# A change to a kernel

A Trainium2 kernel in raw Bass. Each change is traced through the code before it is run; then its result is given, and at the end why.

## The inputs

From the reference program:

~~~python
kernel_name = 'mk_flamingo_gated_d1_seqx_r4_57fc34'
~~~

The reference program's inputs, by name, type and shape:

~~~text
x: float32 [4, 512, 256]
ctx_2048: float32 [4, 512, 512]
mask_BxS2_ik0: int32 [4, 512]
g_xattn: float32 [1]
g_ffn: float32 [1]
L0_xattn_b: float32 [1]
L0_ffn_w_gate: int32 [768, 256]
L0_ffn_w_up: int32 [768, 256]
L0_ffn_w_down: int32 [256, 768]
~~~

## The kernel

This version passes the check below. Parts that the changes do not touch are left out, as marked.

~~~python
from contextlib import ExitStack
import concourse.bass as bass
from concourse import mybir
F32 = mybir.dt.float32
F16 = mybir.dt.float16
BF16 = mybir.dt.bfloat16
I32 = mybir.dt.int32
ALU = mybir.AluOpType
ACT = mybir.ActivationFunctionType
AX = mybir.AxisListType
P = 128
NH, DH = 8, 32
HG = P // DH
NG = NH // HG
NPART = 3
# ... lines 16 to 22 left out
SQUARES = 512
# ... lines 24 to 27 left out
WIDE = "wide_"
FILL_FROM = 1
ON_ACT = ((1, 1), (2, 0), (2, 1), (3, 0), (3, 1))
class Plan:
    def __init__(self, steps, n_early, early_banks, banks, emptied_by):
        self.emptied_by = emptied_by
        self.nth, self.of_kind, self.fill, self.who, self.rank = {}, {}, {}, [], []
        self.banks, self.before, last = [], [], {}
        for place, step in enumerate(steps):
# ... lines 37 to 41 left out
            if engine is not None:
                n = self.fill[step] = len(self.who)
                choice = early_banks if place < n_early else banks
                bank = choice[n % len(choice)]
# ... lines 46 to 50 left out
    def bank(self, step):
        return self.banks[self.fill[step]]
    def filled(self, step):
        return self.fill[step] + 1
    def emptied(self, step):
        n = self.fill[step]
        return self.emptied_by[self.who[n]], self.rank[n]
# ... lines 58 to 61 left out
        mine = [n for n, b in enumerate(self.banks) if b == bank]
# ... lines 63 to 65 left out
    if kind in ("mask_t", "k_stack", "flag_sum", "row_max", "attn_t", "k_block", "fill_t"):
        return "act" if kind == "k_stack" and step[1:] in ON_ACT else "dve"
    if kind in ("mask_rows", "max_t", "q_wide", "n_t"):
# ... lines 69 to 75 left out
def stats_of(which, r):
    first = r - r % 2
    return first if which == 1 and r in STATS_PAIRS.get((1, first), ()) else r
def halves_of(step):
    kind, which, r = step
# ... lines 81 to 83 left out
CODES = {"br": "bias_row", "mc": "mask_cast", "mt": "mask_t", "eb": "exp_bias", "fr": "fill_row", "ft": "fill_t",
         "wu": "warm_up", "wc": "w_cast", "wn": "w_turn", "sq": "squares", "ck": "check", "fs": "flag_sum",
         "ys": "y_scale", "sa": "stats1", "sb": "stats2", "na": "norm1", "nb": "norm2", "ha": "high1", "hb": "high2",
         "la": "low1", "lb": "low2", "du": "dup", "kp": "k_parts", "kr": "k_rest", "ks": "k_stack", "qs": "q_stack",
         "qn": "q_turn", "rm": "row_max", "mx": "max_t", "sc": "scores", "wo": "weigh_o", "wd": "weigh_d",
         "oc": "o_copy", "at": "attn_t", "nt": "n_t", "nn": "n_turn", "hi": "hidden", "pr": "product",
         "hs": "h_split", "do": "down", "fi": "finish", "jp": "jump"}
ORDER = {
    "sp": """
# ... lines 93 to 136 stand in the diff
    r, dot, i = (code[2:] or "0").partition(".")
    r, i = int(r), int(i or 0)
    b, half = divmod(r, 2)
    if name[-1] in "12" and name[:-1] in ("stats", "high", "low"):
        return name[:-1], int(name[-1]), r
    if name in ("q_stack", "attn_t"):
        return name, b, 2 * half + i
# ... lines 144 to 162 left out
def wide_steps(B, MT, NC):
    R = 2 * B
# ... lines 165 to 171 left out
        for half in range(2):
# ... lines 173 to 184 left out
def flamingo_block_kernel(nc, x, ctx, mask, g_xattn, g_ffn, attn_b, w_gate, w_up, w_down, out):
    B, S, D = x.shape
    SK = ctx.shape[1]
    HID = w_gate.shape[0]
    QT, NC, MT, KD = S // P, SK // P, HID // P, D // P
    LAST = NC - 1
    NT, R, SH = B * QT, 2 * B, S // 2
# ... lines 192 to 194 left out
    with stack:
        def sb(name, shape, dt):
            return stack.enter_context(nc.sbuf_tensor(name, shape, dt))
        def sem(name):
            return stack.enter_context(nc.semaphore(name))
        x_sb = sb("x_sb", [P, NT, D], F32)
        kv = sb("kv", [P, B, 2 * D], F32)
        kv_rest = sb("kv_rest", [P, LAST, 2 * D], F32)
        NLB = 4
        norm32 = sb("norm32", [P, NLB, 2, D], F32)
        norm16 = sb("norm16", [P, 2, 2, 2, D], F16)
        q_parts = sb("q_parts", [P, NLB, 2 * NH, 2, 2, DH], F16)
        k_parts = sb("k_parts", [P, 2, NH, 2, 2, DH], F16)
        q_stacks = sb("q_stacks", [P, B, QT, NH, P], F16)
# ... lines 209 to 215 stand in the diff
        w_d_t = sb("w_d_t", [P, KD, MT, P], F16)
        n_t16 = sb("n_t16", [P, 2, 2, 2 * KD, P], F16)
        NHB = 4
        tanh_h = sb("tanh_h", [P, 2, SH], F32)
# ... lines 220 to 231 stand in the diff
        neg_half = sb("neg_half", [P, 4], F32)
        gates = sb("gates", [P, 3], F32)
        tanh_g = sb("tanh_g", [P, 2], F32)
        y_scale = sb("y_scale", [P, 1], F32)
# ... lines 236 to 249 left out
        dump = kv_rest[:, 1:LAST, :].rearrange("p c d -> p (c d)").rearrange("p (b d) -> p b d", b=B)
        NZERO = B * NC + NSUMS
        checks = sb("checks", [P, NZERO + B], F32)
        verdict = sb("verdict", [1, 4], F32)
        wide_flag = sb("wide_flag", [1, 1], I32)
        max_c = sb("max_c", [P, QT, NH, NC], F32)
        neg_max = sb("neg_max", [P, QT, NH], F32)
# ... lines 257 to 263 stand in the diff
        neg_count = sb("neg_count", [1, NF], F32)
        share = sb("share", [1, NF], F32)
        fill_row = sb("fill_row", [P, NF, P], F16)
# ... lines 267 to 269 left out
        max_cols16 = sb("max_cols16", [P, QT, P], F16)
# ... lines 271 to 285 left out
        WORK, SCORES, O_BANK, HID_BANKS, Y_BANK = (0, 1), (2, 3), 4, (5, 6), 7
        def bank32(n):
            return ps[:, n, :]
# ... lines 289 to 294 left out
        def sums_at(wide):
            return bank32(HID_BANKS[0])[:, 0:SH] if wide else bank32(O_BANK)[:, SH:2 * SH]
        x_loaded = [sem(f"x_loaded{r}") for r in range(R)]
        kv_loaded = [sem(f"kv_loaded{b}") for b in range(B)]
        kv_rest_loaded = sem("kv_rest_loaded")
        mask_row_loaded, bias_row_ready = sem("mask_row_loaded"), sem("bias_row_ready")
        fill_row_ready = sem("fill_row_ready")
# ... lines 302 to 308 stand in the diff
        dve_done = sem("dve_done")
        mask_cast, bias_split = sem("mask_cast"), sem("bias_split")
        key_bias_ready, exp_bias_ready = sem("key_bias_ready"), sem("exp_bias_ready")
        checks_made, squares_summed = sem("checks_made"), sem("squares_summed")
        flag_ready = sem("flag_ready")
        k_high, k_low = sem("k_high"), sem("k_low")
        var_ready, rstd_ready = sem("var_ready"), sem("rstd_ready")
        normed1, normed2 = sem("normed1"), sem("normed2")
        norm_high, norm_low, q_doubled = sem("norm_high"), sem("norm_low"), sem("q_doubled")
        w_cast, w_wide_cast = sem("w_cast"), sem("w_wide_cast")
        work_filled = sem("work_filled")
# ... lines 320 to 330 stand in the diff
        stored = sem("stored")
        last_finished, last_stored = sem("last_finished"), sem("last_stored")
        narrow, steps, n_early = narrow_orders(NC)
        wide = wide_steps(B, MT, NC)
        plan = Plan(steps + wide, n_early, WORK + HID_BANKS, WORK, emptied_by)
# ... lines 336 to 338 left out
        def ln_slot(kind, which, r):
            pre = WIDE if kind.startswith(WIDE) else ""
            return norm_place[f"{pre}norm{which}", r] % NLB
        def norm_before(kind, which, r):
            pre = WIDE if kind.startswith(WIDE) else ""
# ... lines 344 to 352 left out
        def wait_norm_used(eng, kind, which, r):
            before = norm_before(kind, which, r)
# ... lines 355 to 361 left out
            elif w == 1:
                if (WIDE + "q_wide", p // 2, NG - 1) in plan.nth:
                    eng.wait_ge(work_filled, plan.filled((WIDE + "q_wide", p // 2, NG - 1)))
            else:
                eng.wait_ge(work_filled, plan.filled((WIDE + "n_t", p)))
# ... lines 367 to 381 left out
        def q_stack_out(step):
            _, b, qt = step
            return (q_stacks[:, b, qt, :, :],
                    bank16(plan.bank(step)).rearrange("p (h k) -> p h k", h=NH))
        def k_half_out(step):
            _, b, g = step
            return (k_stacks[:, b, g * HG:(g + 1) * HG, :],
                    bank32(plan.bank(step)).rearrange("p (h k) -> p h k", h=HG))
        def wide_weights_out(step):
            wh, part = divmod(step[1], 2)
            w, half = divmod(wh, 2)
            M2 = MT // 2
            got = bank32(plan.bank(step))[:, 0:M2 * P].rearrange("p (m k) -> p m k", m=M2)
# ... lines 395 to 406 left out
        def _(sp):
# ... lines 408 to 429 left out
            def run(steps):
                for step in steps:
# ... lines 432 to 456 left out
                    elif kind == "load":
# ... lines 458 to 460 left out
                        if b >= 1:
                            used = plan.nth[WIDE + "weigh_d", b - 1, 1, NG - 1, NC - 1]
                            sp.wait_ge(weighed, used + 1)
# ... lines 464 to 481 left out
            store_rows(R - 1, last_stored)
            sp.wait_ge(last_stored, 16)
            sp.wait_ge(stored, 16 * (R - 1))
# ... lines 485 to 505 stand in the diff
                for step in steps:
                    kind = step[0].removeprefix(WIDE)
                    if kind == "stats":
# ... lines 509 to 525 left out
                    elif kind == "norm2":
                        r = step[1]
                        slot = ln_slot(step[0], 2, r)
                        pre = step[0].replace("norm2", "stats")
                        pool.wait_ge(rstd_ready, plan.nth[pre, 2, r] + 1)
                        wait_norm_used(pool, step[0], 2, r)
                        for i in range(2):
                            ins = pool.tensor_scalar(norm32[:, slot, i, :], x_sb[:, 2 * r + i, :],
                                                     neg_mean[:, small(2, r), i:i + 1], rstd[:, small(2, r), i:i + 1],
                                                     ALU.add, ALU.mult)
# ... lines 536 to 538 left out
                        full, high, low = norm_parts(step)
                        pool.tensor_tensor(low, full, high, ALU.subtract).then_inc(norm_low, 1)
                    elif kind == "k_parts" and step[1]:
                        b = step[1]
# ... lines 543 to 554 stand in the diff
                        pool.wait_ge(h_high, n + 1)
                        pool.tensor_tensor(h16[:, r % 2, m, 1, :], h32[:, n % NHB, :], h16[:, r % 2, m, 0, :],
                                           ALU.subtract).then_inc(h_low, 1)
            mine = narrow["pool"]
# ... lines 559 to 567 left out
        def _(act):
            act.dma_start(mask_row[:, :, :], mask[:, LAST * P:SK].unsqueeze(0)).then_inc(mask_row_loaded, 16)
            act.dma_start(mask_raw[:, :], mask.rearrange("b (c k) -> (b c) k", k=P)).then_inc(mask_loaded, 16)
            act.wait_ge(pool_done, CONSTS)
            act.activation(max_sel16[:, :, :], head_rows[:, :].unsqueeze(2).to_broadcast((P, NH, P)), ACT.Copy
                           ).then_inc(selector_ready, 1)
            def run(steps):
                for step in steps:
                    kind, is_wide = step[0].removeprefix(WIDE), step[0].startswith(WIDE)
                    if kind == "high":
                        _, which, r = step
                        wait_normed(act, ("stats", which, r))
                        old = r - (NLB if which == 1 else 2)
                        if old >= 0:
                            if which == 2 and old in N_BY_DMA:
                                act.wait_ge(n_turned[old], 16)
                            elif which == 1 and old >= Q_BY_DMA:
                                act.wait_ge(q_turned[2 * old], 16)
                                act.wait_ge(q_turned[2 * old + 1], 16)
                            else:
                                act.wait_ge(work_filled, plan.filled(
                                    ("q_stack", old // 2, 2 * (old % 2) + 1) if which == 1 else ("n_t", old)))
                        full, high, _ = norm_parts(step)
                        act.activation(high, full, ACT.Copy).then_inc(norm_high, 1)
# ... lines 592 to 617 left out
                    elif kind == "squares":
# ... lines 619 to 621 left out
                        if i < NSUMS - 1:
                            w, part = divmod(i, MT * D // SQUARES)
# ... lines 624 to 633 left out
                    elif kind == "q_wide":
                        act.wait_ge(work_filled, plan.filled(step))
                        act.activation(q_wide[:, step[2], :], bank32(plan.bank(step)),
                                       ACT.Copy).then_inc(emptied_by["act"], 1)
                    elif kind == "max_t":
                        n = plan.nth[step]
                        act.wait_ge(work_filled, plan.filled(step))
                        if is_wide:
                            act.activation(max_rows[:, n % 2, :], bankb(plan.bank(step))[:, 0:SH],
                                           ACT.Copy).then_inc(emptied_by["act"], 1)
                        else:
                            act.activation(max_rows16[:, n % 2, :], bank16(plan.bank(step))[:, 0:SH],
                                           ACT.Copy).then_inc(emptied_by["act"], 1)
                    elif kind == "scores":
                        b, c, j = step[1], step[4], plan.nth[step]
                        act.wait_ge(scores_filled, j + 1)
                        act.wait_ge(key_bias_ready if is_wide else exp_bias_ready, 1)
                        if j >= NPB:
                            act.wait_ge(weighed, (j - NPB) // 2 + 1)
                        n = b * NC + c
# ... lines 654 to 683 stand in the diff
                        if r >= 2:
                            act.wait_ge(hid_filled, plan.nth[step[0].replace("n_t", "hidden"), r - 2, MT - 1] + 1)
                        if is_wide:
                            act.activation(n_t32[:, r % 2, :, :].rearrange("p k (t s) -> p k t s", t=2),
                                            bank32(plan.bank(step)).rearrange("p (k t s) -> p k t s", k=KD, t=2),
                                           ACT.Copy).then_inc(emptied_by["act"], 1)
                        else:
                            act.activation(n_t16[:, r % 2, :, :, :].rearrange("p t k s -> p k t s"),
                                            bank16(plan.bank(step)).rearrange("p (k t s) -> p k t s", k=2 * KD, t=2),
                                           ACT.Copy).then_inc(emptied_by["act"], 1)
# ... lines 694 to 700 left out
                    elif kind == "h_split":
                        _, r, m = step
# ... lines 703 to 706 left out
                        act.activation(h16[:, r % 2, m, 0, :], h32[:, n % NHB, :], ACT.Copy).then_inc(h_high, 1)
# ... lines 708 to 717 left out
        def _(dve):
            count = [0]
            def mine(ins):
                ins.then_inc(dve_done, 1)
                count[0] += 1
            def wait_mine():
                dve.wait_ge(dve_done, count[0])
# ... lines 725 to 763 left out
            def run(steps):
                for step in steps:
                    kind, is_wide = step[0].removeprefix(WIDE), step[0].startswith(WIDE)
                    if kind == "stats":
                        _, which, r = step
                        halves = halves_of(step)
                        if which == 1:
                            for h in halves:
# ... lines 772 to 778 stand in the diff
                        wait_mine()
                        for h in halves:
                            for i in range(2):
# ... lines 782 to 784 left out
                        if which == 2 or norm1_on_pool((step[0].replace("stats", "norm1"), r)):
                            mine(dve.tensor_scalar(neg_mean[:, at, :], mv[:, at, :, 0], -1.0, None, ALU.mult))
# ... lines 787 to 789 left out
                    elif kind == "norm1" and not norm1_on_pool(step):
                        r = step[1]
                        slot = ln_slot(step[0], 1, r)
                        dve.wait_ge(rstd_ready, plan.nth[step[0].replace("norm1", "stats"), 1, r] + 1)
# ... lines 794 to 796 left out
                        for i in range(2):
                            ins = dve.tensor_scalar(norm32[:, slot, i, :], x_sb[:, 2 * r + i, :],
                                                    mv[:, small(1, r), i, 0:1], rstd[:, small(1, r), i:i + 1],
                                                    ALU.subtract, ALU.mult)
                        ins.then_inc(normed1, 1)
                    elif kind == "dup":
                        r = step[1]
                        dve.wait_ge(norm_low, plan.nth["low", 1, r] + 1)
                        src, dst = (q_parts[:, r % NLB, :, a, :, :].rearrange("p h l d -> p h (l d)")
# ... lines 806 to 817 stand in the diff
                        mine(dve.reciprocal(share[:, :], neg_count[:, :]))
                        wait_mine()
                        dve.scalar_tensor_tensor(out=fill_row[0:1, :, :], in0=mask_row[:, FILL_FROM:B, :], scalar=1.0,
                                                 in1=share[:, :].unsqueeze(2).to_broadcast((1, NF, P)),
                                                 op0=ALU.subtract, op1=ALU.mult).then_inc(fill_row_ready, 1)
                    elif kind == "fill_t":
                        dve.wait_ge(work_filled, plan.filled(step))
                        dve.tensor_tensor(fillers[:, :, :],
                                          bank32(plan.bank(step))[:, 0:NF * P].rearrange("p (b k) -> p b k", b=NF),
                                          last_mask[:, FILL_FROM:B].unsqueeze(2).to_broadcast((P, NF, P)),
                                          ALU.mult).then_inc(emptied_by["dve"], 1)
# ... lines 829 to 842 left out
                    elif kind == "k_parts":
                        b = step[1]
                        dve.wait_ge(kv_loaded[b], 16)
                        full, high, _ = key_parts(b)
                        if b >= 2:
                            dve.wait_ge(work_filled, plan.filled(("k_stack", b - 2) if b - 2 < FILL_FROM else ("k_stack", b - 2, 1)))
# ... lines 849 to 891 left out
                    elif kind == "k_block":
                        _, b, c, g = step
# ... lines 894 to 898 left out
                        ins.then_inc(emptied_by["dve"], 1)
                    elif kind == "row_max":
                        _, b, c, qt, g = step
                        dve.wait_ge(work_filled, plan.filled(step))
                        h, first = 2 * b + qt // 2, qt % 2 == 0 and g == 0
# ... lines 904 to 908 left out
                        else:
                            if first and h == 0:
                                dve.wait_ge(zeros_written, 1)
                            if first and h >= 2:
                                dve.wait_ge(work_filled, plan.filled(("max_t", h - 2)))
                            dst = max_cols16[:, qt, g * HG:(g + 1) * HG]
                        dve.tensor_reduce(dst, bank32(plan.bank(step)).rearrange("p (h k) -> p h k", h=HG),
                                          AX.X, ALU.max, negate=not is_wide).then_inc(emptied_by["dve"], 1)
                    elif kind == "max_split":
# ... lines 918 to 920 left out
                        dve.wait_ge(*plan.emptied((row_max, b, LAST, 2 * (h % 2) + 1, NG - 1)))
                        before = plan.of_kind["max_t"][plan.nth[WIDE + "max_t", h] - 2]
                        dve.wait_ge(work_filled, plan.filled(before))
# ... lines 924 to 929 left out
                        wait_mine()
                        mine(dve.tensor_copy(max_parts[:, qts, 1, :], max_rest[:, qts, :]))
                        wait_mine()
# ... lines 933 to 953 stand in the diff
                        got = bank32(HID_BANKS[n % 2])
                        dve.wait_ge(tanh_done, n + 1)
                        mine(dve.scalar_tensor_tensor(out=gated[:, n % 2, :], in0=tanh_h[:, n % 2, :], scalar=1.0,
                                                      in1=got[:, 0:SH], op0=ALU.add, op1=ALU.mult))
                        wait_mine()
                        if is_wide:
# ... lines 960 to 966 left out
                        dve.scalar_tensor_tensor(out=dst, in0=got[:, SH:2 * SH],
                                                 scalar=0.5 * W_SCALE * W_SCALE * H_SHRINK, in1=gated[:, n % 2, :],
                                                 op0=ALU.mult, op1=ALU.mult).then_inc(h_made, 1)
# ... lines 970 to 993 left out
        def _(pe):
# ... lines 995 to 999 left out
            def open_work(step):
                last = plan.last_user(step)
# ... lines 1002 to 1004 left out
            def run(steps):
                for step in steps:
                    kind, is_wide = step[0].removeprefix(WIDE), step[0].startswith(WIDE)
                    of = lambda name: step[0].replace(kind, name)
# ... lines 1009 to 1029 left out
                    elif kind == "q_stack":
                        _, b, qt = step
# ... lines 1032 to 1061 left out
                    elif kind == "w_wide":
                        wh, part = divmod(step[1], 2)
                        w, half = divmod(wh, 2)
# ... lines 1065 to 1071 left out
                    elif kind == "q_wide":
                        _, b, g = step
# ... lines 1074 to 1080 left out
                    elif kind == "k_block":
                        _, b, c, g = step
# ... lines 1083 to 1087 left out
                    elif kind == "row_max":
                        _, b, c, qt, g = step
# ... lines 1090 to 1118 left out
                    elif kind == "max_t":
# ... lines 1120 to 1123 left out
                        else:
                            pe.wait_ge(*plan.emptied(("row_max", h // 2, LAST, 2 * (h % 2) + 1, NG - 1)))
# ... lines 1126 to 1131 left out
                        ins.then_inc(work_filled, 1)
                    elif kind == "scores":
                        _, b, half, g, c, pair = step
                        j = plan.nth[step]
                        if j == 0 or is_wide:
                            pe.wait_ge(selector_ready, 2 if is_wide else 1)
                        if j >= 2:
                            pe.wait_ge(exp_done, j - 1)
                        pe.wait_ge(*plan.emptied((of("max_t"), 2 * b + half)))
                        rows = plan.nth[of("max_t"), 2 * b + half] % 2
                        at = slice(half * SH, (half + 1) * SH)
                        for i in range(2):
# ... lines 1144 to 1151 left out
                            ins = pe.matmul(dst, (max_sel if is_wide else max_sel16)[:, h, :],
                                            (max_rows if is_wide else max_rows16)[:, rows, :], start=False, stop=True,
                                            skip_group_check=True)
                        ins.then_inc(scores_filled, 1)
                    elif kind in ("weigh_o", "weigh_d"):
                        _, b, half, g, c = step
                        values = kind == "weigh_o"
# ... lines 1159 to 1170 stand in the diff
                            pr = probs[:, (j0 + j // 2) % NPB, (j % 2) * SH:(j % 2 + 1) * SH]
                            if values:
                                ins = pe.matmul(bank32(O_BANK)[part, 0:SH],
                                                chunk_kv(b, c)[:, D + h * DH:D + (h + 1) * DH], pr,
# ... lines 1175 to 1194 stand in the diff
                    elif kind == "n_t":
                        r = step[1]
                        n = open_work(step)
                        if is_wide:
                            pe.wait_ge(normed2, plan.nth[of("norm2"), r] + 1)
# ... lines 1200 to 1213 left out
                        ins.then_inc(work_filled, 1)
                    elif kind == "hidden":
                        _, r, m = step
                        n = plan.nth[step]
                        if m == 0:
                            if not is_wide and r in N_BY_DMA:
                                pe.wait_ge(n_turned[r], 16)
                            else:
                                pe.wait_ge(*plan.emptied((of("n_t"), r)))
                            if r == 0:
                                if is_wide:
                                    for i in range(12):
                                        pe.wait_ge(*plan.emptied((of("w_wide"), i)))
                                    pe.wait_ge(o_copied, len(plan.of_kind["o_copy"]))
# ... lines 1228 to 1247 left out
                    elif kind == "down":
                        _, r, m = step
# ... lines 1250 to 1283 left out
_OUTS = [((4, 512, 256), 'float32')]
def kernel(**inputs):
# ... lines 1286 to 1300 left out
    got = tuple(r.results[0][f"out_{i}_dram"] for i in range(len(_OUTS)))
    return got[0]
~~~

## The check

Each version is built for the chip and then run in the instruction-level simulator with its race detector on. The run must end, and the outputs must be finite and agree with the reference within bounds. A version can fail by a data race, a semaphore race, a deadlock, NaN or inf, wrong values, a read of memory that it has not written, or a refusal by the build. The simulator fills memory that was never written with NaN and refuses most reads of bytes that still belong to an earlier tile.

## Change 1, to the kernel above

~~~diff
--- before.py
+++ after.py
@@ -93,44 +93,43 @@
         qn2 wn0 qn3 wn1 wn2 nn0 qn4 qn5 nn1 nn2 qn6 fi0 nn3 qn7 nn4 fi1 nn5 nn6 fi2 fi3 fi4 fi5 fi6 fi7""",
     "pe": """
         wu1 mt ft wu2 wu5 qs0.0 ks0 qs0.1 wu0 qs1.0 rm0.0 rm0.1 rm0.2 rm0.3 wu4 rm1.0 rm1.1 mx0 qs1.1 wu7 sc0.0 sc0.1
-        sc0.2 sc0.3 wo0.0 rm1.2 rm1.3 wo0.1 wd0.0 wd0.1 mx1 ks1.0 ks1.1 sc1.0 at0.0 at0.1 sc1.1 sc1.2 rm2.0 rm2.1 wo1.0
-        sc1.3 rm2.2 wu3 rm2.3 rm3.0 rm3.1 wo1.1 wd1.0 wd1.1 mx2 wu6 sc2.0 rm3.2 at1.0 sc2.1 rm3.3 at1.1 sc2.2 sc2.3
-        wo2.0 mx3 ks2.0 hi0.0 hi0.1 wo2.1 wd2.0 wd2.1 hi0.2 hi0.3 sc3.0 sc3.1 hi0.4 at2.0 hi0.5 at2.1 sc3.2 do0.0 hi1.0
-        hi1.1 wo3.0 sc3.3 ks2.1 hi1.2 rm4.0 rm4.1 hi1.3 wo3.1 wd3.0 wd3.1 hi1.4 rm4.2 do0.1 at3.0 hi1.5 rm4.3 do0.2
-        ks3.0 do0.3 mx4 do0.4 do0.5 sc4.0 at3.1 hi2.0 sc4.1 hi2.1 sc4.2 sc4.3 wo4.0 hi2.2 rm5.0 rm5.1 hi2.3 rm5.2 wo4.1
-        wd4.0 wd4.1 hi2.4 rm5.3 do1.0 do1.1 do1.2 at4.0 at4.1 hi2.5 mx5 hi3.0 ks3.1 sc5.0 hi3.1 sc5.1 do1.3 hi3.2 sc5.2
-        rm6.0 rm6.1 hi3.3 do1.4 do1.5 sc5.3 hi3.4 wo5.0 hi3.5 wo5.1 wd5.0 wd5.1 rm6.2 rm6.3 hi4.0 hi4.1 do2.0 do2.1
-        at5.0 mx6 hi4.2 sc6.0 sc6.1 rm7.0 rm7.1 hi4.3 hi4.4 at5.1 sc6.2 do2.2 rm7.2 rm7.3 do2.3 sc6.3 wo6.0 mx7 hi4.5
-        sc7.0 sc7.1 wo6.1 wd6.0 wd6.1 do2.4 sc7.2 sc7.3 at6.0 wo7.0 at6.1 do2.5 wo7.1 wd7.0 wd7.1 do3.0 fs hi5.0 hi5.1
-        at7.0 do3.1 at7.1 hi5.2 hi5.3 do3.2 do3.3 hi5.4 hi5.5 do3.4 do3.5 hi6.0 hi6.1 do4.0 do4.1 do4.2 hi6.2 hi6.3 nt7
-        do4.3 hi6.4 hi6.5 do4.4 do4.5 hi7.0 hi7.1 do5.0 do5.1 do5.2 hi7.2 do5.3 do5.4 do5.5 hi7.3 hi7.4 do6.0 do6.1
-        hi7.5 do6.2 do6.3 do6.4 do6.5 do7.0 do7.1 do7.2 do7.3 do7.4 do7.5""",
+        sc0.2 sc0.3 wo0.0 wd0.0 rm1.2 rm1.3 wo0.1 wd0.1 mx1 ks1.0 ks1.1 sc1.0 at0.0 at0.1 sc1.1 sc1.2 rm2.0 rm2.1
+        wo1.0 wd1.0 sc1.3 rm2.2 wu3 rm2.3 rm3.0 rm3.1 wo1.1 wd1.1 mx2 wu6 sc2.0 rm3.2 at1.0 sc2.1 rm3.3 at1.1 sc2.2
+        sc2.3 wo2.0 wd2.0 mx3 ks2.0 hi0.0 hi0.1 wo2.1 wd2.1 hi0.2 hi0.3 sc3.0 sc3.1 hi0.4 at2.0 hi0.5 at2.1 sc3.2
+        do0.0 hi1.0 hi1.1 wo3.0 wd3.0 sc3.3 ks2.1 hi1.2 rm4.0 rm4.1 hi1.3 wo3.1 wd3.1 hi1.4 rm4.2 do0.1 at3.0 hi1.5
+        rm4.3 do0.2 ks3.0 do0.3 mx4 do0.4 do0.5 sc4.0 at3.1 hi2.0 sc4.1 hi2.1 sc4.2 sc4.3 wo4.0 wd4.0 hi2.2 rm5.0
+        rm5.1 hi2.3 rm5.2 wo4.1 wd4.1 hi2.4 rm5.3 do1.0 do1.1 do1.2 at4.0 at4.1 hi2.5 mx5 hi3.0 ks3.1 sc5.0 hi3.1
+        sc5.1 do1.3 hi3.2 sc5.2 rm6.0 rm6.1 hi3.3 do1.4 do1.5 sc5.3 hi3.4 wo5.0 wd5.0 hi3.5 wo5.1 wd5.1 rm6.2 rm6.3
+        hi4.0 hi4.1 do2.0 do2.1 at5.0 mx6 hi4.2 sc6.0 sc6.1 rm7.0 rm7.1 hi4.3 hi4.4 at5.1 sc6.2 do2.2 rm7.2 rm7.3
+        do2.3 sc6.3 wo6.0 wd6.0 mx7 hi4.5 sc7.0 sc7.1 wo6.1 wd6.1 do2.4 sc7.2 sc7.3 at6.0 wo7.0 wd7.0 at6.1 do2.5
+        wo7.1 wd7.1 do3.0 fs hi5.0 hi5.1 at7.0 do3.1 at7.1 hi5.2 hi5.3 do3.2 do3.3 hi5.4 hi5.5 do3.4 do3.5 hi6.0 hi6.1
+        do4.0 do4.1 do4.2 hi6.2 hi6.3 nt7 do4.3 hi6.4 hi6.5 do4.4 do4.5 hi7.0 hi7.1 do5.0 do5.1 do5.2 hi7.2 do5.3
+        do5.4 do5.5 hi7.3 hi7.4 do6.0 do6.1 hi7.5 do6.2 do6.3 do6.4 do6.5 do7.0 do7.1 do7.2 do7.3 do7.4 do7.5""",
     "dve": """
         sa0 fr kp0 sa1 na0 mc na1 kr0 du0 br mt ft du1 ks0 kp1 sa2 rm0.0 rm0.1 rm0.2 rm0.3 sa4 rm1.0 eb kp2 rm1.1 du2
-        sa6 rm1.2 rm1.3 ks1.0 du3 at0.0 at0.1 rm2.0 sb0 kp3 rm2.1 rm2.2 rm2.3 du4 rm3.0 rm3.1 rm3.2 at1.0 rm3.3 at1.1
-        sb1 du5 pr0.0 pr0.1 pr0.2 pr0.3 pr0.4 pr0.5 at2.0 at2.1 pr1.0 pr1.1 sb2 rm4.0 rm4.1 pr1.2 pr1.3 rm4.2 at3.0
-        rm4.3 pr1.4 pr1.5 ys at3.1 fi0 sb3 pr2.0 du6 pr2.1 rm5.0 pr2.2 pr2.3 rm5.1 du7 rm5.2 rm5.3 pr2.4 at4.0 at4.1
-        pr2.5 pr3.0 sb4 pr3.1 pr3.2 pr3.3 fi1 rm6.0 rm6.1 pr3.4 pr3.5 rm6.2 rm6.3 pr4.0 pr4.1 ck at5.0 pr4.2 rm7.0
-        rm7.1 pr4.3 at5.1 rm7.2 rm7.3 sb5 pr4.4 pr4.5 at6.0 at6.1 fi2 sb6 fs pr5.0 pr5.1 at7.0 at7.1 pr5.2 pr5.3 sb7
-        pr5.4 pr5.5 fi3 pr6.0 pr6.1 pr6.2 pr6.3 pr6.4 pr6.5 fi4 pr7.0 pr7.1 pr7.2 fi5 pr7.3 pr7.4 pr7.5 fi6 jp fi7""",
+        sa6 oc0.0 rm1.2 rm1.3 oc0.1 ks1.0 du3 at0.0 at0.1 rm2.0 sb0 kp3 rm2.1 oc1.0 rm2.2 rm2.3 du4 rm3.0 rm3.1 oc1.1
+        rm3.2 at1.0 rm3.3 at1.1 sb1 du5 oc2.0 pr0.0 pr0.1 oc2.1 pr0.2 pr0.3 pr0.4 pr0.5 at2.0 at2.1 pr1.0 pr1.1 sb2
+        oc3.0 rm4.0 rm4.1 pr1.2 pr1.3 oc3.1 rm4.2 at3.0 rm4.3 pr1.4 pr1.5 ys at3.1 fi0 sb3 pr2.0 du6 pr2.1 oc4.0 rm5.0
+        pr2.2 pr2.3 rm5.1 du7 rm5.2 oc4.1 rm5.3 pr2.4 at4.0 at4.1 pr2.5 pr3.0 sb4 pr3.1 pr3.2 pr3.3 fi1 rm6.0 rm6.1
+        pr3.4 oc5.0 pr3.5 oc5.1 rm6.2 rm6.3 pr4.0 pr4.1 ck at5.0 pr4.2 rm7.0 rm7.1 pr4.3 at5.1 rm7.2 rm7.3 sb5 pr4.4
+        oc6.0 pr4.5 oc6.1 at6.0 oc7.0 at6.1 fi2 sb6 oc7.1 fs pr5.0 pr5.1 at7.0 at7.1 pr5.2 pr5.3 sb7 pr5.4 pr5.5 fi3
+        pr6.0 pr6.1 pr6.2 pr6.3 pr6.4 pr6.5 fi4 pr7.0 pr7.1 pr7.2 fi5 pr7.3 pr7.4 pr7.5 fi6 jp fi7""",
     "act": """
-        ha0 ha1 qs0.0 qs0.1 qs1.0 wc0 ha2 wc1 mx0 qs1.1 sc0.0 sc0.1 sc0.2 ha3 sc0.3 oc0.0 ha4 wc2 mx1 oc0.1 sc1.0 ks1.1
-        sq0 sc1.1 sq1 sc1.2 sc1.3 oc1.0 sq2 ha5 hb0 mx2 oc1.1 sc2.0 ha6 sc2.1 sq3 oc2.0 mx3 sc2.2 sc2.3 hi0.0 ks2.0
-        hi0.1 ha7 hb1 hi0.2 hs0.0 hs0.1 hi0.3 oc2.1 sc3.0 hs0.2 hi0.4 hi0.5 sc3.1 hs0.3 hs0.4 hs0.5 hi1.0 hi1.1 sc3.2
-        ks2.1 sc3.3 hs1.0 oc3.0 hi1.2 hs1.1 hi1.3 sq4 hb2 hs1.2 oc3.1 sq5 hi1.4 hs1.3 hi1.5 ks3.0 mx4 sc4.0 hi2.0 sc4.1
-        sq6 sc4.2 hi2.1 hs1.4 sc4.3 hs1.5 oc4.0 hi2.2 hb3 hs2.0 hi2.3 oc4.1 hs2.1 hs2.2 hs2.3 hi2.4 hs2.4 hi2.5 mx5
-        hi3.0 sc5.0 hi3.1 ks3.1 hs2.5 sc5.1 hs3.0 hi3.2 sc5.2 hb4 sq7 hi3.3 sc5.3 hi3.4 hs3.1 oc5.0 sq8 hi3.5 sq9 hs3.2
-        hs3.3 hs3.4 oc5.1 hs3.5 hi4.0 hi4.1 mx6 hs4.0 hi4.2 sc6.0 sc6.1 hi4.3 hs4.1 sc6.2 sc6.3 hi4.4 mx7 oc6.0 hs4.2
-        sc7.0 hi4.5 sc7.1 hb5 oc6.1 hs4.3 sc7.2 sc7.3 oc7.0 hs4.4 hs4.5 oc7.1 hi5.0 hi5.1 hb6 hi5.2 hi5.3 hs5.0 hs5.1
-        hi5.4 hs5.2 hi5.5 hs5.3 hi6.0 hs5.4 hi6.1 hb7 hs5.5 hi6.2 hs6.0 hi6.3 hs6.1 nt7 hi6.4 hs6.2 hi6.5 hs6.3 hs6.4
-        hi7.0 hs6.5 hs7.0 hi7.1 hi7.2 hi7.3 hi7.4 hs7.1 hs7.2 hs7.3 hi7.5 hs7.4 hs7.5""",
+        ha0 ha1 qs0.0 qs0.1 qs1.0 wc0 ha2 wc1 mx0 qs1.1 sc0.0 sc0.1 sc0.2 ha3 sc0.3 ha4 wc2 mx1 sc1.0 ks1.1 sq0 sc1.1
+        sq1 sc1.2 sc1.3 sq2 ha5 hb0 mx2 sc2.0 ha6 sc2.1 sq3 mx3 sc2.2 sc2.3 hi0.0 ks2.0 hi0.1 ha7 hb1 hi0.2 hs0.0
+        hs0.1 hi0.3 sc3.0 hs0.2 hi0.4 hi0.5 sc3.1 hs0.3 hs0.4 hs0.5 hi1.0 hi1.1 sc3.2 ks2.1 sc3.3 hs1.0 hi1.2 hs1.1
+        hi1.3 sq4 hb2 hs1.2 sq5 hi1.4 hs1.3 hi1.5 ks3.0 mx4 sc4.0 hi2.0 sc4.1 sq6 sc4.2 hi2.1 hs1.4 sc4.3 hs1.5 hi2.2
+        hb3 hs2.0 hi2.3 hs2.1 hs2.2 hs2.3 hi2.4 hs2.4 hi2.5 mx5 hi3.0 sc5.0 hi3.1 ks3.1 hs2.5 sc5.1 hs3.0 hi3.2 sc5.2
+        hb4 sq7 hi3.3 sc5.3 hi3.4 hs3.1 sq8 hi3.5 sq9 hs3.2 hs3.3 hs3.4 hs3.5 hi4.0 hi4.1 mx6 hs4.0 hi4.2 sc6.0 sc6.1
+        hi4.3 hs4.1 sc6.2 sc6.3 hi4.4 mx7 hs4.2 sc7.0 hi4.5 sc7.1 hb5 hs4.3 sc7.2 sc7.3 hs4.4 hs4.5 hi5.0 hi5.1 hb6
+        hi5.2 hi5.3 hs5.0 hs5.1 hi5.4 hs5.2 hi5.5 hs5.3 hi6.0 hs5.4 hi6.1 hb7 hs5.5 hi6.2 hs6.0 hi6.3 hs6.1 nt7 hi6.4
+        hs6.2 hi6.5 hs6.3 hs6.4 hi7.0 hs6.5 hs7.0 hi7.1 hi7.2 hi7.3 hi7.4 hs7.1 hs7.2 hs7.3 hi7.5 hs7.4 hs7.5""",
     "pool": """
-        sa0 sa1 la0 la1 sa2 na2 kp1 na3 la2 sa4 na4 la3 sa6 la4 at0.0 at0.1 na5 sb0 nb0 na6 lb0 kp2 la5 at1.0 at1.1
-        na7 sb1 nb1 lb1 la6 hs0.0 hs0.1 kp3 hs0.2 hs0.3 at2.0 hs0.4 at2.1 hs0.5 sb2 nb2 lb2 hs1.0 at3.0 hs1.1 hs1.2
-        hs1.3 la7 at3.1 sb3 nb3 hs1.4 hs1.5 lb3 hs2.0 hs2.1 hs2.2 hs2.3 hs2.4 at4.0 at4.1 sb4 nb4 hs2.5 lb4 hs3.0
-        hs3.1 hs3.2 hs3.3 hs3.4 at5.0 hs3.5 hs4.0 hs4.1 at5.1 sb5 nb5 lb5 hs4.2 hs4.3 at6.0 at6.1 hs4.4 sb6 nb6 hs4.5
-        lb6 at7.0 at7.1 hs5.0 hs5.1 sb7 hs5.2 hs5.3 nb7 hs5.4 lb7 hs5.5 hs6.0 hs6.1 hs6.2 hs6.3 hs6.4 hs6.5 hs7.0
-        hs7.1 hs7.2 hs7.3 hs7.4 hs7.5""",
+        sa0 sa1 la0 la1 sa2 na2 kp1 na3 la2 sa4 na4 la3 sa6 la4 na5 sb0 nb0 na6 lb0 kp2 la5 na7 sb1 nb1 lb1 la6 hs0.0
+        hs0.1 kp3 hs0.2 hs0.3 hs0.4 hs0.5 sb2 nb2 lb2 hs1.0 hs1.1 hs1.2 hs1.3 la7 sb3 nb3 hs1.4 hs1.5 lb3 hs2.0 hs2.1
+        hs2.2 hs2.3 hs2.4 sb4 nb4 hs2.5 lb4 hs3.0 hs3.1 hs3.2 hs3.3 hs3.4 hs3.5 hs4.0 hs4.1 sb5 nb5 lb5 hs4.2 hs4.3
+        hs4.4 sb6 nb6 hs4.5 lb6 hs5.0 hs5.1 sb7 hs5.2 hs5.3 nb7 hs5.4 lb7 hs5.5 hs6.0 hs6.1 hs6.2 hs6.3 hs6.4 hs6.5
+        hs7.0 hs7.1 hs7.2 hs7.3 hs7.4 hs7.5""",
 }
 def step_of(code, c):
     name = CODES[code[:2]]
@@ -209,7 +208,7 @@
         k_stacks = sb("k_stacks", [P, B, NH, P], F16)
         NPB = 8
         probs = sb("probs", [P, NPB, 2 * SH], F32)
-        o_sb = sb("o_sb", [P, 2, NG + 1, SH], F32)
+        o_sb = sb("o_sb", [P, 2, NG, SH], F32)
         w_raw = sb("w_raw", [P, 3, MT * D], I32)
         w16 = sb("w16", [P, 3, MT * D], F16)
         w_gu_t = sb("w_gu_t", [P, 2, MT, KD, P], F16)
@@ -220,12 +219,10 @@
         gated = sb("gated", [P, 2, SH], F32)
         h32 = sb("h32", [P, NHB, SH], F32)
         h16 = sb("h16", [P, 2, MT, 2, SH], F16)
-        attn = sb("attn", [P, 2, D], F32)
         ident32 = sb("ident32", [P, P], F32)
         ident16 = sb("ident16", [P, P], F16)
         identb = sb("identb", [P, P], BF16)
-        ones32 = sb("ones32", [P, 1], F32)
-        sum_cols = sb("sum_cols", [P, NG, DH], F32)
+        ones32 = sb("ones32", [P, DH], F32)
         head_rows = sb("head_rows", [P, NH], BF16)
         max_sel = sb("max_sel", [P, NH, P], BF16)
         ones_b = sb("ones_b", [P, P], BF16)
@@ -257,7 +254,7 @@
         max_rest = sb("max_rest", [P, QT, NH], F32)
         max_cols = sb("max_cols", [P, QT, P], BF16)
         max_rows = sb("max_rows", [P, 2, SH], BF16)
-        recip = sb("recip", [P, 2, NH], F32)
+        recip = sb("recip", [P, 2, SH], F32)
         mask_row = sb("mask_row", [1, B, P], I32)
         bias_row = sb("bias_row", [P, FILL_FROM, P], BF16)
         NF = B - FILL_FROM
@@ -302,7 +299,7 @@
         mask_loaded, gates_loaded = sem("mask_loaded"), sem("gates_loaded")
         w_loaded = [sem(f"w_loaded{i}") for i in range(3)]
         pool_done = sem("pool_done")
-        CONSTS = 15 + NPART
+        CONSTS = 13 + NPART
         selector_ready = sem("selector_ready")
         zeros_written = sem("zeros_written")
         tanh_ready = sem("tanh_ready")
@@ -320,11 +317,10 @@
         emptied_by = {"dve": sem("work_emptied_dve"), "act": sem("work_emptied_act")}
         max_split = sem("max_split")
         scores_filled, exp_done = sem("scores_filled"), sem("exp_done")
-        o_summed, weighed, o_copied = sem("o_summed"), sem("weighed"), sem("o_copied")
+        weighed, summed_inverse, o_copied = sem("weighed"), sem("summed_inverse"), sem("o_copied")
         q_turned = {t: sem(f"q_turned{t}") for t in range(2 * Q_BY_DMA, 2 * R)}
         n_turned = {r: sem(f"n_turned{r}") for r in N_BY_DMA}
         w_turned = [sem(f"w_turned{i}") for i in range(3)]
-        x1_ready = sem("x1_ready")
         hid_filled, tanh_done, h_made = sem("hid_filled"), sem("tanh_done"), sem("h_made")
         h_high, h_low, down_done = sem("h_high"), sem("h_low"), sem("down_done")
         y_read = sem("y_read")
@@ -485,21 +481,19 @@
         @block.gpsimd
         def _(pool):
             pool.memset(ones_b[:, :], 1.0).then_inc(pool_done, 1)
-            for m in (bias_row[:, :, :], fill_row[:, :, :], ident32[:, :], ident16[:, :], identb[:, :], sum_cols[:, :, :]):
+            for m in (bias_row[:, :, :], fill_row[:, :, :], ident32[:, :], ident16[:, :], identb[:, :]):
                 pool.memset(m, 0.0).then_inc(pool_done, 1)
             pool.memset(neg_half[:, :], -0.5).then_inc(pool_done, 1)
             pool.memset(ones32[:, :], 1.0).then_inc(pool_done, 1)
             pool.memset(ones16[:, :], 1.0).then_inc(pool_done, 1)
             pool.memset(head_rows[:, :], 0.0).then_inc(pool_done, 1)
-            pool.wait_ge(pool_done, 11)
+            pool.wait_ge(pool_done, 10)
             for m in (ident32, ident16, identb):
                 pool.affine_select(out=m[:, :], in_=m[:, :], compare_op=ALU.not_equal, fill=1.0, base=0,
                                    pattern=[[-1, P]], channel_multiplier=1).then_inc(pool_done, 1)
-            pool.affine_select(out=sum_cols[:, :, :], in_=sum_cols[:, :, :], compare_op=ALU.not_equal, fill=1.0,
-                               base=0, pattern=[[-1, NG], [1, DH]], channel_multiplier=0).then_inc(pool_done, 1)
             for part in range(NPART):
                 if part:
-                    pool.wait_ge(pool_done, 15 + part)
+                    pool.wait_ge(pool_done, 13 + part)
                 pool.affine_select(out=head_rows[:, :], in_=head_rows[:, :], compare_op=ALU.not_equal, fill=1.0,
                                    base=-NH * part, pattern=[[-1, NH]], channel_multiplier=1).then_inc(pool_done, 1)
             def run(steps):
@@ -543,12 +537,6 @@
                         pool.wait_ge(k_high, b + 1)
                         full, high, low = key_parts(b)
                         pool.tensor_tensor(low, full, high, ALU.subtract).then_inc(k_low, 1)
-                    elif kind == "attn_t":
-                        n = plan.nth[step]
-                        t = step[1] * QT + step[2]
-                        pool.wait_ge(*plan.emptied(step))
-                        pool.tensor_tensor(x_sb[:, t, :], x_sb[:, t, :], attn[:, n % 2, :],
-                                           ALU.add).then_inc(x1_ready, 1)
                     elif kind == "h_split":
                         _, r, m = step
                         n = r * MT + m
@@ -654,30 +642,6 @@
                         act.activation(probs[:, j % NPB, :], bank32(SCORES[j % 2]), ACT.Exp,
                                        bias=key_bias[:, n:n + 1] if is_wide else exp_bias[:, b:b + 1]
                                        ).then_inc(exp_done, 1)
-                    elif kind == "o_copy":
-                        _, b, half, g = step
-                        n = plan.nth[step]
-                        act.wait_ge(o_summed, n + 1)
-                        if n >= 2 * NG and g == 0:
-                            pb, ph = plan.of_kind["o_copy"][n - 2 * NG][1:3]
-                            pre = plan.of_kind["o_copy"][n - 2 * NG][0].replace("o_copy", "attn_t")
-                            if (pre, pb, 2 * ph + 1) in plan.nth:
-                                act.wait_ge(work_filled, plan.filled((pre, pb, 2 * ph + 1)))
-                        buf = (n // NG) % 2
-                        if g < NG - 1:
-                            act.activation(o_sb[:, buf, g, :], bank32(O_BANK)[:, 0:SH], ACT.Copy
-                                           ).then_inc(o_copied, 1)
-                        else:
-                            last = (step[0].replace("o_copy", "weigh_d"), b, half, g, LAST)
-                            act.wait_ge(weighed, plan.nth[last] + 1)
-                            if is_wide:
-                                act.activation(o_sb[:, buf, NG, :], sums_at(True), ACT.Copy)
-                                act.activation(o_sb[:, buf, g, :], bank32(O_BANK)[:, 0:SH], ACT.Copy
-                                               ).then_inc(o_copied, 1)
-                            else:
-                                act.activation(o_sb[:, buf, g:g + 2, :],
-                                               bank32(O_BANK).rearrange("p (g s) -> p g s", g=2), ACT.Copy
-                                               ).then_inc(o_copied, 1)
                     elif kind == "n_t":
                         r = step[1]
                         act.wait_ge(work_filled, plan.filled(step))
@@ -772,7 +736,7 @@
                                 dve.wait_ge(x_loaded[h], 32 if is_wide else 16)
                         else:
                             attn_t = (step[0].replace("stats", "attn_t"), r // 2, 2 * (r % 2) + 1)
-                            dve.wait_ge(x1_ready, plan.nth[attn_t] + 1)
+                            dve.wait_ge(*plan.emptied(attn_t))
                         for h in halves:
                             for i in range(2):
                                 mine(dve.bn_stats(stats[:, small(which, h), i, :], x_sb[:, 2 * h + i, :]))
@@ -806,12 +770,12 @@
                                     for a in range(2))
                         dve.tensor_copy(dst, src).then_inc(q_doubled, 1)
                     elif kind == "bias_row":
-                        dve.wait_ge(pool_done, 11)
+                        dve.wait_ge(pool_done, 10)
                         dve.wait_ge(mask_row_loaded, 16)
                         dve.tensor_scalar(bias_row[0:1, :, :], mask_row[:, 0:FILL_FROM, :], -SHUT_OUT, SHUT_OUT, ALU.mult, ALU.add
                                           ).then_inc(bias_row_ready, 1)
                     elif kind == "fill_row":
-                        dve.wait_ge(pool_done, 11)
+                        dve.wait_ge(pool_done, 10)
                         dve.wait_ge(mask_row_loaded, 16)
                         mine(dve.tensor_reduce(neg_count[:, :], mask_row[:, FILL_FROM:B, :], AX.X, ALU.add, negate=True))
                         wait_mine()
@@ -933,21 +897,25 @@
                         dve.tensor_tensor(max_parts[:, qts, 2, :], max_rest[:, qts, :], max_parts[:, qts, 1, :],
                                           ALU.subtract).then_inc(max_split, 1)
                     elif kind == "attn_t":
+                        t = step[1] * QT + step[2]
+                        dve.wait_ge(work_filled, plan.filled(step))
+                        if plan.nth[step] == 0:
+                            dve.wait_ge(tanh_ready, 1)
+                        dve.scalar_tensor_tensor(out=x_sb[:, t, :], in0=bank32(plan.bank(step))[:, 0:D],
+                                                 scalar=tanh_g[:, 0:1], in1=x_sb[:, t, :],
+                                                 op0=ALU.mult, op1=ALU.add).then_inc(emptied_by["dve"], 1)
+                    elif kind == "o_copy":
+                        _, b, half, g = step
                         n = plan.nth[step]
-                        got = bank32(plan.bank(step))
-                        dve.wait_ge(work_filled, plan.filled(step))
-                        if n == 0:
-                            dve.wait_ge(tanh_ready, 1)
-                        if n >= 2:
-                            dve.wait_ge(x1_ready, n - 1)
-                        sums = got[:, NG * P:(NG + 1) * P].rearrange("p (j d) -> p d j", d=DH)[:, 0:NG, :]
-                        mine(dve.reciprocal(recip[:, n % 2, :].rearrange("p (g j) -> p g j", g=NG), sums))
-                        wait_mine()
-                        dve.scalar_tensor_tensor(
-                            out=attn[:, n % 2, :].rearrange("p (h d) -> p h d", d=DH),
-                            in0=got[:, 0:NG * P].rearrange("p (h d) -> p h d", d=DH), scalar=tanh_g[:, 0:1],
-                            in1=recip[:, n % 2, :].unsqueeze(2).to_broadcast((P, NH, DH)),
-                            op0=ALU.mult, op1=ALU.mult).then_inc(emptied_by["dve"], 1)
+                        dve.wait_ge(weighed, plan.nth[step[0].replace("o_copy", "weigh_d"), b, half, g, LAST] + 1)
+                        dve.reciprocal(recip[:, n % 2, :], sums_at(is_wide)).then_inc(summed_inverse, 1)
+                        if n >= 2 * NG:
+                            o_step, pb, ph, _ = plan.of_kind["o_copy"][n - 2 * NG]
+                            old = (o_step.replace("o_copy", "attn_t"), pb, 2 * ph + 1)
+                            dve.wait_ge(work_filled, plan.filled(old))
+                        dve.wait_ge(summed_inverse, n + 1)
+                        dve.tensor_tensor(o_sb[:, (n // NG) % 2, g, :], bank32(O_BANK)[:, 0:SH], recip[:, n % 2, :],
+                                          ALU.mult).then_inc(o_copied, 1)
                     elif kind == "product":
                         _, r, m = step
                         n = plan.nth[step]
@@ -1159,12 +1127,9 @@
                         first, last = not is_wide or c == 0, c == LAST
                         j0 = plan.nth[of("scores"), b, half, g, c, 0]
                         pe.wait_ge(exp_done, j0 + 2)
-                        if first or not values:
-                            before = plan.nth[of("o_copy"), b, half, g]
-                            if values and before:
-                                pe.wait_ge(o_copied, before)
-                            if not values and before > g:
-                                pe.wait_ge(o_copied, before - g)
+                        before = plan.nth[of("o_copy"), b, half, g]
+                        if first and before:
+                            pe.wait_ge(o_copied, before)
                         for j in range(HG):
                             h = g * HG + j
                             part = slice(j * DH, (j + 1) * DH)
@@ -1175,20 +1140,18 @@
                                                 start=first, stop=last, tile_position=(0, j * DH),
                                                 skip_group_check=True)
                             else:
-                                ins = pe.matmul(sums_at(is_wide)[part, :], sum_cols[:, g, :], pr,
-                                                start=(is_wide and g == 0 and c == 0), stop=(last and g == NG - 1),
+                                ins = pe.matmul(sums_at(is_wide)[part, :], ones32[:, :], pr,
+                                                start=(is_wide and first), stop=last,
                                                 tile_position=(0, j * DH), skip_group_check=True)
                         if not values:
                             ins.then_inc(weighed, 1)
-                        elif last:
-                            ins.then_inc(o_summed, 1)
                     elif kind == "attn_t":
                         _, b, qt = step
                         n = open_work(step)
                         copied = plan.nth[of("o_copy"), b, qt // 2, NG - 1]
                         pe.wait_ge(o_copied, copied + 1)
                         at = slice((qt % 2) * P, (qt % 2 + 1) * P)
-                        for g in range(NG + 1):
+                        for g in range(NG):
                             ins = pe.transpose(bank32(n)[:, g * P:(g + 1) * P],
                                                o_sb[:, (copied // NG) % 2, g, at], ident32[:, :])
                         ins.then_inc(work_filled, 1)
~~~

### Trace

1. Inventory, in diff order.
   - ORDER: on PE each `wdR.0` moves behind `woR.0`. The `oc` steps leave ACT and enter DVE. The `at` steps leave Pool.
   - `o_sb` loses plane NG, `attn` and `sum_cols` go, `ones32` becomes [P, DH], and `recip` becomes [P, 2, SH].
   - `CONSTS` is 13+NPART. `o_summed` and `x1_ready` go, and `summed_inverse` arrives.
   - Pool: one memset and one affine_select are gone, the waits are 10 and 13+part, and the `attn_t` branch is removed.
   - ACT: the `o_copy` branch is removed.
   - DVE: `stats` 2 waits on `emptied(attn_t)`, the pool waits are 10, `attn_t` adds straight into `x_sb`, and there is a new `o_copy`.
   - PE: the `weigh` waits and start flags change, `ones32` is the stationary operand, and `attn_t` makes NG transposes.

2. Constants. `ones_b` 1, five memsets 6, `neg_half` 7, `ones32` 8, `ones16` 9, `head_rows` 10: this matches `wait_ge(pool_done, 10)`. Three affine_selects give 13. Head part 1 waits 14, which part 0 supplies; part 2 waits 15; the total is 16 = 13+3. The counts agree.

3. Does the narrow `weigh_d` with `start=(is_wide and first)` = False accumulate onto old sums? In narrow, `first` is True, so each `weigh_o` matmul has start=True in quadrant j of O_BANK. The Trainium skill's PSUM page says such a matmul clears the bits of the whole 2 KiB bank over the quadrants written, without touching data. The four `weigh_o` matmuls cover quadrants 0 to 3, and `wdR.g` now follows `woR.g` immediately. Columns SH:2*SH therefore have clear bits and are overwritten. With the old PE order, g=1 would still have cleared the bits, but g=0's sums would have been lost; the reorder removes that. All eight R have the adjacent pairs in the new PE string.

4. Wide sums. They live in HID_BANKS[0], start at c == 0 in each quadrant, and accumulate to LAST. Both kinds wait `o_copied >= before` at c == 0, so g=1 cannot overwrite g=0 before DVE reads it. Wide `hidden` at r == 0 still waits for every `o_copy`. The wide step order itself is left out, but `sp` frees `kv_rest` by `weighed` alone, which agrees with `weigh_d` following `weigh_o`.

5. Values. `ones32[:, :]` is K=128, M=32, so every partition of quadrant j holds head j's key sum per query. That matches the layout of O_BANK[:, 0:SH], so the [P,SH] product divides correctly. The transposes place head g*4+j at columns g*128+j*32, which is h*32+d, the layout of `x_sb`. The gate `tanh_g[:, 0:1]` multiplies, then x is added. This equals the old formula up to rounding.

6. Operands. `reciprocal` has one PSUM input and an SBUF output. `tensor_tensor` takes O_BANK and SBUF `recip`; `scalar_tensor_tensor` takes one PSUM bank and SBUF `x_sb`. Each has one PSUM tensor, as the VectorE rule demands, and GpSimd touches no PSUM.

7. Can DVE read O_BANK while PE writes it? `o_copy` n waits for `weighed` of its own g. Matmuls complete in program order by the TensorE page, so `weigh_o` has also landed. PE's next `weigh_o` (n+1) waits `o_copied >= n+1`, which is incremented by the product, the last reader. The reciprocal before it is covered by `dve.wait_ge(summed_inverse, n + 1)`, which also closes the same-engine read after write.

8. `recip[n % 2]` reuse: the reciprocal of n+2 waits for `weigh_d` n+2, which sits behind `o_copied >= n+2`, so product n is done. `o_sb` has two buffers: n=4 (r2, g0) looks up o_copy 0, giving b=0, ph=0, so it waits for `attn_t` (0,1), the last transpose of r0. n=5 looks up o_copy 1 and gets the same step. n=16, the first wide one, looks up o_copy 12 (r6) and waits for narrow `attn_t` (3,1). Each reader is covered.

9. `x_sb` with the add on DVE. Pool or DVE `norm1` of the rows precedes their q_stack, scores and weigh, and so `work_filled` for `attn_t`. `stats` 2 waits `emptied(attn_t)` for the second tile, and in-order completion covers the first. Pool's `norm2` waits `rstd_ready`, downstream of those stats. Is any sbR before its atR.1 in DVE's list? sb0, sb1, sb2, sb3, sb4, sb5, sb6 and sb7 all stand after at0.1 to at7.1, so no self-wait.

10. Waits lost with removed blocks. Pool's `attn_t` waited on emptied, now program data flow on DVE. `x1_ready >= n-1` guarded `attn`, which is gone. ACT's `o_summed` is replaced by `weighed`. The `tanh_ready` wait is kept.

11. Deadlock, first trips. PE: wo0.0 wd0.0 rm1.2 rm1.3 wo0.1 (needs oc0.0) wd0.1 mx1. DVE: rm1.1 du2 sa6 oc0.0 rm1.2 rm1.3 oc0.1 ks1.0. No crossing. wo1.1 needs oc1.0; DVE has it after rm2.1, and PE fills rm2.1 before wo1.0. oc1.1 follows rm3.1 on DVE; PE's wd1.1 follows rm3.1.

12. Middle. ACT has mx3 before sc2.2. PE fills mx3 after sc2.3 and wo2.0: sc2.3 is j=11 and needs `exp_done >= 10`, wo2.0 needs 10, and ACT gives both by sc2.1. oc2.1 stands behind pr0.1; PE issues hi0.1 before wo2.1. oc3.1 stands behind pr1.3; hi1.3 precedes wo3.1. oc4.0 is behind pr2.1 and hi2.1 precedes wo4.0. oc5.0 is behind pr3.4, with hi3.4 before wo5.0, and oc5.1 is behind pr3.5, with hi3.5 before wo5.1.

13. Last trips. PE: wo6.0 wd6.0 mx7 hi4.5 … wo6.1 wd6.1 … at6.0 wo7.0 wd7.0 at6.1 do2.5 wo7.1 wd7.1. DVE: oc6.0 pr4.5 oc6.1 at6.0 oc7.0 at6.1 fi2 sb6 oc7.1. Each pair meets in order. ACT's sc7.0 (j=28) needs `weighed >= 11`, that is wd5.0, long done. The DVE order of bank-emptying steps is unchanged, so the ranks keep their meaning.

14. Is `ones32` used elsewhere as a one-column operand? The `flag_sum` matmul is not printed. If it wrote `ones32[:, :]` to one row, M would now be 32; `[:, 0:1]` would be untouched. The deciding line is left out, and it remains the main residual risk, along with unseen uses of removed names.

15. Space. Per partition: `o_sb` −2048, `attn` −2048, `sum_cols` −256, `recip` +1984, `ones32` +124 bytes. It shrinks.

16. Weighing. No fault follows from printed lines. The riskiest new access is DVE's read of the sums half of O_BANK against PE's next start-flag matmul; `pe.wait_ge(o_copied, before)` closes it. The forecast is a pass, with the unprinted `ones32` uses as the reservation.

Verdict before the run: it passes the check (chance of passing: 85 in 100).

### Result

The version passed the check.

## Why change 1 passed

A near version deadlocked:

~~~text
DeadlockException: Deadlock detected!
simulate(): machine quiescent with 29 timeline(s) still parked — deadlock:
  core 0 I-2067: parked on SemWait { wait: SyncWait { sync_type: semaphore, id: 144, ant_name: Some("work_filled"), wait_mode: sem_ge_imm, wait_value: Some(41), wait_reg: None }, receive_overhead_ns: 7 }
  core 0 I-322: parked on SemWait { wait: SyncWait { sync_type: semaphore, id: 135, ant_name: Some("var_ready"), wait_mode: sem_ge_imm, wait_value: Some(9), wait_reg: None }, receive_overhead_ns: 35 }
[cut]
~~~

From that version to this one:

~~~diff
--- before.py
+++ after.py
@@ -110,6 +110,6 @@
         sa6 oc0.0 rm1.2 rm1.3 oc0.1 ks1.0 du3 at0.0 at0.1 rm2.0 sb0 kp3 rm2.1 oc1.0 rm2.2 rm2.3 du4 rm3.0 rm3.1 oc1.1
         rm3.2 at1.0 rm3.3 at1.1 sb1 du5 oc2.0 pr0.0 pr0.1 oc2.1 pr0.2 pr0.3 pr0.4 pr0.5 at2.0 at2.1 pr1.0 pr1.1 sb2
-        rm4.0 rm4.1 oc3.0 pr1.2 pr1.3 rm4.2 at3.0 rm4.3 oc3.1 pr1.4 pr1.5 ys at3.1 fi0 sb3 pr2.0 du6 pr2.1 rm5.0 oc4.0
-        pr2.2 pr2.3 rm5.1 du7 rm5.2 rm5.3 oc4.1 pr2.4 at4.0 at4.1 pr2.5 pr3.0 sb4 pr3.1 pr3.2 pr3.3 fi1 rm6.0 rm6.1
+        oc3.0 rm4.0 rm4.1 pr1.2 pr1.3 oc3.1 rm4.2 at3.0 rm4.3 pr1.4 pr1.5 ys at3.1 fi0 sb3 pr2.0 du6 pr2.1 oc4.0 rm5.0
+        pr2.2 pr2.3 rm5.1 du7 rm5.2 oc4.1 rm5.3 pr2.4 at4.0 at4.1 pr2.5 pr3.0 sb4 pr3.1 pr3.2 pr3.3 fi1 rm6.0 rm6.1
         pr3.4 oc5.0 pr3.5 oc5.1 rm6.2 rm6.3 pr4.0 pr4.1 ck at5.0 pr4.2 rm7.0 rm7.1 pr4.3 at5.1 rm7.2 rm7.3 sb5 pr4.4
         oc6.0 pr4.5 oc6.1 at6.0 oc7.0 at6.1 fi2 sb6 oc7.1 fs pr5.0 pr5.1 at7.0 at7.1 pr5.2 pr5.3 sb7 pr5.4 pr5.5 fi3
~~~

DVE runs its ORDER string in program order, so each R's two `oc` steps must precede that R's first `at` step. PE's `attn_t` branch has `pe.wait_ge(o_copied, copied + 1)`. For R = 3 the second `o_copy` is number 7, so the wait is for 8. DVE's `attn_t` waits for `plan.filled(step)`.

The passing string has `pr1.3 oc3.1 rm4.2 at3.0`, so the eighth increment comes before DVE waits for PE's transposes. The near version has `rm4.2 at3.0 rm4.3 oc3.1`. There DVE waits at at3.0 for `work_filled`, PE waits at at3.0 for `o_copied` 8, and oc3.1, which would give it, stands behind DVE's wait.

The message names neither engine nor step, but the printed PE string gives the count. With one fill for each `mt`, `ft`, `qs`, `ks`, `rm`, `mx` and `at` code, at3.0 is the 41st, so the parked `work_filled` 41 fits DVE at at3.0. The `var_ready` 9 is likely the wait for sb3, the ninth stats step in DVE's and Pool's strings, which DVE reaches only after at3.1. The lines that turn codes into steps are left out, so both counts assume one step for each code. The other moves (oc3.0, oc4.0, oc4.1) close no cycle: in the near string oc3.0 follows rm4.1, which PE fills before wo3.1, and oc4.1 still precedes at4.0.

The rule comes from the code's waits and the engine's own order.

On a chip. No chip run of this version is shown, and a pass in the simulator leaves that open.

The trace in hindsight. The deadlock steps 11 to 13 carry the result, but no step names the pair that matters most, oc3.1 before at3.0. Step 12 tests oc3.1 only against hi1.3. Step 13 lists oc6.1 before at6.0 without stating the rule.

Step 3 is false in "g=0's sums would have been lost". With the old PE order wo0.0 wo0.1 wd0.0, wo0.1 waits for `o_copied` 1, oc0.0 waits for wd0.0, and wd0.0 stands behind wo0.1, so it would hang (not run).

Steps 4 and 14 rest on left-out lines: the wide order and the `flag_sum` operand. The pass settles the `ones32` and removed-name doubts for the simulator.

To carry over. When a copy moves to the engine that also consumes the later transpose, check for every row block that this engine's order string puts all the copies the transpose waits for before its own wait on that transpose.
